# A change to a kernel

A Trainium2 kernel in raw Bass. Each change is traced through the code before it is run; then its result is given, and at the end why.

## The inputs

The reference program's inputs, by name, type and shape:

~~~text
x: float32 [1, 2048, 256]
ctx_1024: float32 [1, 1601, 256]
mask_BxSxS2_ik1: int32 [1, 2048, 1601]
L0_attn_wq: float32 [256, 256]
L0_attn_w_down: float32 [256, 128]
L0_attn_wk_up: float32 [128, 256]
L0_attn_wv_up: float32 [128, 256]
L0_attn_wo: float32 [256, 256]
L0_xattn_Wq: float32 [1024, 256]
L0_xattn_bq: float32 [1024]
L0_xattn_Wk: float32 [1024, 256]
L0_xattn_bk: float32 [1024]
L0_xattn_Wv: float32 [1024, 256]
L0_xattn_bv: float32 [1024]
L0_xattn_Wo: float32 [256, 1024]
L0_xattn_bo: float32 [256]
L0_ffn_weight: float32 [256, 256]
L0_ffn_ln_gamma: float32 [256]
L0_ffn_ln_beta: float32 [256]
~~~

## The kernel

This version passes the check below. Parts that the changes do not touch are left out, as marked.

~~~python
from contextlib import ExitStack
import concourse.bass as bass
from concourse import mybir
F32 = mybir.dt.float32
BF16 = mybir.dt.bfloat16
I32 = mybir.dt.int32
U32 = mybir.dt.uint32
ALU = mybir.AluOpType
ACT = mybir.ActivationFunctionType
AX_X = mybir.AxisListType.X
ReduceOp = bass.bass_isa.ReduceOp
P = 128
T, E = 2048, 256
EC = E // P
H, D = 16, 16
HALF = D // 2
TILES = T // P
BLK = 512
NB = T // BLK
TPB = BLK // P
PAGE = 64
G = 4
NG = H // G
VW = D + 1
LN_EPS = 1e-5
ATTN_SCALE = float(D) ** -0.5
Q_PIECES = [0, 0, 0, 1, 1, 2]
K_PIECES = [0, 1, 2, 0, 1, 0]
TERM_ROWS = D * len(Q_PIECES)
SHIFT_ROWS = 2
SHIFTED = TERM_ROWS + SHIFT_ROWS
STACK = SHIFTED + TPB
# ... lines 33 to 40 left out
def banks(psum, first, n=1):
    return psum[:, first * BLK:(first + n) * BLK]
def load_stack(dma, io, q_rows, k_rows, b, loaded):
    row = H * BLK
    d = [io["pieces"][s, b] for s in range(2)]
    for n, rows in ((0, 3), (1, 2), (2, 1)):
        at = sum(D * Q_PIECES.count(m) for m in range(n))
        src = bass.AP(d[0].tensor, d[0].offset + n * D * row, [[0, rows], [row, D], [1, row]])
        dma.dma_start(q_rows[at:at + D * rows, :, :].rearrange("p h t -> p (h t)"), src).then_inc(loaded, 16)
    for at, rows in ((0, 3), (3, 2), (5, 1)):
# ... lines 51 to 56 stand in the diff
        src = bass.AP(table.tensor, 0, [[BLK, STACK - TERM_ROWS], [0, H], [1, BLK]]).bitcast(BF16)
        dma.dma_start(rows[TERM_ROWS:STACK, :, :], src).then_inc(loaded, 16)
def front_views(q_stacks):
    room = (("cw_q", HC, E + 1), ("wo", EC, E), ("b_k", HC, 1), ("b_v", HC, 1), ("cw_o", 5, E)), \
           (("cw_k", HC, E), ("cw_v", HC, E)), \
           (("ctx_t", EC, S2), ("cw_o_rest", HC - 5, E))
    views = {}
    for stack, names in zip(q_stacks, room):
        flat, at = stack[:, :, :].rearrange("p h t -> p (h t)").bitcast(F32), 0
# ... lines 66 to 71 left out
def max_units(b):
    units = [[(h, r, c, BLK, 0)] for c in range(b) for r in range(TPB) for h in range(G)]
    for r in range(TPB):
        keys = P * (r + 1)
        per = BLK // keys
        per = per if G % per == 0 else 1
        units += [[(h + n, r, b, keys, n * keys) for n in range(per)] for h in range(0, G, per)]
    return units
def self_attention(nc, ctx, io, keep, psum):
    def sb(name, shape, dt=F32):
        return ctx.enter_context(nc.sbuf_tensor(name, shape, dt))
    def sem(name):
        return ctx.enter_context(nc.semaphore(name))
    x, ident, v_all, attn = keep["x"], keep["ident"], keep["v_all"], keep["attn"]
    q_stack, k_stack = keep["q_stack"], keep["k_stack"]
    v_group = sb("v_group", [P, TILES, G, VW])
    probs = sb("probs", [P, 2, G, BLK])
    out_t = sb("out_t", [P, NG, BLK])
    part_max = sb("part_max", [P, G, TPB, NB])
    neg_max = sb("neg_max", [P, G * TPB])
    shift = sb("shift", [G * TPB, SHIFT_ROWS, P], BF16)
    rsum = sb("rsum", [P, TPB, G])
# ... lines 94 to 96 left out
    rot, rest = (whole(q_stack[2]).bitcast(F32)[:, n * half:(n + 1) * half].rearrange("p (u t) -> p u t", u=4)
                 for n in range(2))
    prod_a, prod_b = (whole(q_stack[3]).bitcast(F32)[:, n * half:(n + 1) * half].rearrange("p (u t) -> p u t", u=4)
                      for n in range(2))
    piece = [whole((k_stack[2], k_stack[2], k_stack[3])[n])[:, n % 2 * 2 * half:(n % 2 + 1) * 2 * half]
             .rearrange("p (r u t) -> p r u t", r=2, u=4) for n in range(3)]
    xn_t = whole(k_stack[3]).bitcast(F32)[:, half:2 * half].rearrange("p (r c t) -> p r c t", r=2, c=EC)
# ... lines 104 to 109 left out
    stats = sb("stats", [P, TILES, 6])
    mv = sb("mv", [P, TILES, 2])
    var = sb("var", [P, TILES])
    rstd = sb("rstd", [P, TILES])
    minus_half = sb("minus_half", [P, TPB])
    eps = sb("eps", [P, TPB])
    x_bank = [banks(psum, 0), banks(psum, 1)]
    lat_bank = banks(psum, 2)
    v_bank = [banks(psum, 2), banks(psum, 3)]
    qk_bank = [[banks(psum, 4), banks(psum, 5)], [banks(psum, 6), banks(psum, 7)]]
# ... lines 120 to 126 stand in the diff
    const_ready = sem("const_ready")
    stats_done = sem("stats_done")
    mv_done = sem("mv_done")
    var_done = sem("var_done")
    rstd_done = sem("rstd_done")
    xn_ready = sem("xn_ready")
    xt_ready = sem("xt_ready")
    xt_copied = sem("xt_copied")
    lat_ready = sem("lat_ready")
    lat_copied = sem("lat_copied")
    v_ready = sem("v_ready")
    v_copied = sem("v_copied")
    qk_ready = sem("qk_ready")
    prod_done = sem("prod_done")
    rot_done = sem("rot_done")
# ... lines 142 to 148 stand in the diff
    m_read = sem("m_read")
    neg_max_done = sem("neg_max_done")
    shift_done = sem("shift_done")
    shift_sent = sem("shift_sent")
    prefetched = sem("prefetched")
    s_ready = sem("s_ready")
    exp_done = sem("exp_done")
    v_staged = sem("v_staged")
    pv_done = sem("pv_done")
# ... lines 158 to 162 left out
    steps = [TPB * (b + 1) for b in range(NB)]
    order = [(b, g) for b in range(NB) for g in range(NG)]
    stream = []
    for k, (b, _) in enumerate(order):
# ... lines 167 to 170 left out
    def cut(k):
        if k + 2 >= len(order):
            return len(stream)
        b, g = order[k + 2]
        return stream.index(("unit", k + 2, 0)) + AHEAD[b][min(g, 1)] + 1
    parts = [stream[:cut(-1)]]
    for k, (b, g) in enumerate(order):
        part = stream[cut(k - 1):cut(k)]
        done = {NG - 2: [k - 2, k - 1] + ([k - 3] if b else []), NG - 1: [k - 1]}.get(g, [])
        for n, kk in enumerate(sorted(done)):
# ... lines 181 to 189 left out
    LOOPED = NG - 2
    def entries_of(b, g):
        static = isinstance(g, int)
        k = b * NG + (g if static else 0)
        for at, (what, kk, n) in enumerate(parts[k + 1]):
# ... lines 195 to 200 left out
    def s_base(b, g):
        return g * steps[b] + NG * sum(steps[:b])
    def index(b, g):
        return g + NG * b
    def first_col(b, s):
        return max(0, s - TPB * b) * P
    def following(b, g):
        if not isinstance(g, int) or g + 1 < NG:
            return b, g + 1
        return (b + 1, 0) if b + 1 < NB else None
    def chunks_before(b, g):
        return g * (b + 1) + NG * sum(range(b + 1))
    def groups(engine, b, body):
        with engine.Fori(0, LOOPED) as g:
            body(b, g)
        for g in range(LOOPED, NG):
            body(b, g)
    with nc.Block() as block:
# ... lines 219 to 239 stand in the diff
                                                  ("cw_v", "Wv", 0, HC), ("cw_o", "WoT", 0, 5),
                                                  ("cw_o_rest", "WoT", 5, HC)):
                    src = io[source].rearrange("(c p) e -> p c e", p=P)[:, first:last, :]
                    sp.dma_start(into[name][:, :, 0:E], src).then_inc(prefetched, 16)
                sp.dma_start(into["ctx_t"], io["ctxT"].rearrange("(c p) s -> p c s", p=P)).then_inc(prefetched, 16)
                with nc.allow_non_contiguous_dma(reason="bias vectors by partition"):
                    for name, source in (("cw_q", "bq"), ("b_k", "bk"), ("b_v", "bv")):
# ... lines 247 to 265 stand in the diff
        def _(pool):
            nc.gpsimd.memset(minus_half[:, :], -0.5).then_inc(const_ready, 1)
            nc.gpsimd.memset(eps[:, :], LN_EPS).then_inc(const_ready, 1)
            nc.gpsimd.memset(v_all[:, :, :, D:VW], 1.0).then_inc(const_ready, 1)
            pool.wait_ge(const_ready, 3)
            def norm(tb):
                tiles = slice(tb * TPB, (tb + 1) * TPB)
                pool.wait_ge(mv_done, tb * TPB + TPB)
                nc.gpsimd.tensor_tensor(var[:, tiles], mv[:, tiles, 1], eps[:, :], ALU.add).then_inc(var_done, 1)
                pool.wait_ge(var_done, tb + 1)
                nc.gpsimd.tensor_tensor(rstd[:, tiles], var[:, tiles], minus_half[:, :], ALU.pow)\
                    .then_inc(rstd_done, 1)
            def rotate(tb):
                for u in range(4):
                    pool.wait_ge(prod_done, tb * 8 + 2 * u + 2)
                    if tb:
                        pool.wait_ge(piece_done[0], (tb - 1) * 4 + u + 1)
                        pool.wait_ge(rest_done, (tb - 1) * 4 + u + 1)
                    op = ALU.add if u % 2 else ALU.subtract
# ... lines 285 to 291 stand in the diff
                    nc.gpsimd.tensor_tensor(piece[2][:, tb % 2, u, :], rest[:, u, :], piece[1][:, tb % 2, u, :],
                                            ALU.subtract).then_inc(piece_done[2], 1)
# ... lines 294 to 303 stand in the diff
            pool.wait_ge(v_copied, 2 * NB)
            for b in range(NB):
                for c in range(b + 1):
                    if 0 < b and c < b:
                        pool.wait_ge(pv_done, s_base(b, 0) - steps[b - 1] + (c + 1) * TPB)
                    stage(b, 0, c)
                with pool.Fori(1, NG) as g:
                    for c in range(b + 1):
                        pool.wait_ge(pv_done, s_base(b, g) + ((c + 1) * TPB - steps[b]))
                        stage(b, g, c)
        @block.vector
        def _(dve):
            def measure(tb):
                for k in range(TPB):
                    nc.vector.bn_stats(out=stats[:, tb * TPB + k, :], in_=x[:, tb * TPB + k, :])\
                        .then_inc(stats_done, 1)
                dve.wait_ge(stats_done, tb * TPB + TPB)
                for k in range(TPB):
                    nc.vector.bn_aggr(out=mv[:, tb * TPB + k, :], in_=stats[:, tb * TPB + k, :]).then_inc(mv_done, 1)
# ... lines 323 to 328 left out
            def turn_by_angle(tb, s):
                dve.wait_ge(qk_ready, tb * 2 + s + 1)
                even, odd = qk_bank[s]
                for u, a, b in ((2 * s, cos, sin), (2 * s + 1, sin, cos)):
                    if tb:
                        dve.wait_ge(rot_done, (tb - 1) * 4 + u + 1)
                    nc.vector.tensor_tensor(prod_a[:, u, :], even, a[:, tb, :], ALU.mult).then_inc(prod_done, 1)
                    nc.vector.tensor_tensor(prod_b[:, u, :], odd, b[:, tb, :], ALU.mult).then_inc(prod_done, 1)
            def remainder(tb):
                for u in range(4):
                    if tb:
                        dve.wait_ge(piece_done[2], (tb - 1) * 4 + u + 1)
# ... lines 341 to 360 stand in the diff
                    dve.wait_ge(m_ready, at + 1)
                    if what == "unit":
                        if n == 0:
                            dve.wait_ge(neg_max_done, index(b, g))
                        unit = units[b][n]
                        h, r, c, keys, _ = unit[0]
                        m = len(unit)
                        src = bank[:, 0:m * keys].rearrange("p (m k) -> p m k", m=m)
                        nc.vector.tensor_reduce(part_max[:, h:h + m, r, c:c + 1], src, axis=AX_X,
# ... lines 370 to 374 left out
                    elif what == "turn":
                        dve.wait_ge(shift_sent, index(b, g) * 16 * SHIFT_ROWS)
                        rows = bank[0:G * TPB, 0:P]
                        nc.vector.tensor_copy(shift[:, 0, :], rows).then_inc(shift_done, 1)
                        dve.wait_ge(shift_done, index(b, g) * 2 + 1)
                        nc.vector.tensor_tensor(shift[:, 1, :], rows, shift[:, 0, :],
                                                ALU.subtract).then_inc(shift_done, 1)
                        dve.wait_ge(shift_done, index(b, g) * 2 + 2)
                        dve.sem_inc(m_read, 1)
                    else:
                        if index(b, g):
                            dve.wait_ge(out_done, index(b, g))
                        view = bank.rearrange("p (r h w) -> p r h w", r=TPB, h=G)
                        nc.vector.reciprocal(rsum[:, :, :], view[:, :, :, D]).then_inc(rsum_done, 1)
                        dve.wait_ge(rsum_done, index(b, g) + 1)
                        dst = attn[:, TPB * b:TPB * (b + 1), g * G * D:(g + 1) * G * D]
                        nc.vector.tensor_tensor(dst.rearrange("p r (h d) -> p r h d", h=G), view[:, :, :, 0:D],
                                                rsum[:, :, :].unsqueeze(3).to_broadcast([P, TPB, G, D]),
                                                ALU.mult).then_inc(out_done, 1)
                        dve.wait_ge(out_done, index(b, g) + 1)
# ... lines 395 to 400 left out
        def _(act):
            nc.scalar.dma_start(w_q, io["wq"].rearrange("(c p) e -> p c e", p=P)).then_inc(w_loaded, 16)
            nc.scalar.dma_start(w_lat, io["w_down"].rearrange("(c p) e -> p c e", p=P)).then_inc(w_loaded, 16)
            nc.scalar.dma_start(w_k, io["wk_up"]).then_inc(w_loaded, 16)
            nc.scalar.dma_start(w_v, io["wv_up"]).then_inc(w_loaded, 16)
            for tb in range(NB):
                for name, tile in (("cos", cos), ("sin", sin)):
                    src = bass.AP(io[name].tensor, tb * BLK, [[T, HALF], [0, H], [1, BLK]])
                    nc.scalar.dma_start(tile[:, tb, :], src).then_inc(rope_loaded[tb], 16)
            def take(tb):
                for c in range(EC):
                    act.wait_ge(xt_ready, tb * EC + c + 1)
                    if tb >= 2:
                        act.wait_ge(qk_ready, (tb - 2) * 2 + 1)
                        act.wait_ge(lat_ready, tb - 1)
                    nc.scalar.activation(xn_t[:, tb % 2, c, :], x_bank[c], ACT.Copy).then_inc(xt_copied, 1)
            def latent(tb):
                act.wait_ge(lat_ready, tb + 1)
                if tb:
# ... lines 420 to 457 stand in the diff
                if not isinstance(n, int) or n >= 2:
                    act.wait_ge(pv_done, n - 1)
                for h in range(G):
                    act.wait_ge(s_ready, n * G + h + 1)
                    nc.scalar.activation(probs[:, s % 2, h, col:BLK], s_bank[h][:, col:BLK], ACT.Exp,
# ... lines 463 to 475 stand in the diff
        @block.tensor
        def _(pe):
            def turn(tb):
                pe.wait_ge(xn_ready, tb * TPB + TPB)
                if tb:
                    pe.wait_ge(xt_copied, tb * EC)
                for c in range(EC):
                    for k in range(TPB):
                        last = nc.tensor.transpose(x_bank[c][:, k * P:(k + 1) * P],
                                                   xn[:, tb * TPB + k, c * P:(c + 1) * P], ident[:, :])
                    last.then_inc(xt_ready, 1)
            def queries(tb):
                pe.wait_ge(xt_copied, tb * EC + EC)
                if tb:
                    pe.wait_ge(prod_done, tb * 8 - 4)
                for n in range(2):
                    for c in range(EC):
                        last = nc.tensor.matmul(qk_bank[0][n], w_q[:, c, n * P:(n + 1) * P],
                                                xn_t[:, tb % 2, c, :], start=c == 0, stop=c == EC - 1)
# ... lines 495 to 506 stand in the diff
                for n in range(2):
# ... lines 508 to 513 stand in the diff
                    if k % 2:
                        last.then_inc(v_ready, 1)
            def maxima(entries):
                for what, b, g, n, at, since_last, bank in entries:
                    if since_last is not None:
                        pe.wait_ge(m_read, at + (1 - since_last))
                    if what == "unit":
                        for h, r, c, keys, col in units[b][n]:
                            out = bank[:, col:col + keys]
                            rows = STACK if c == b else TERM_ROWS
                            last = nc.tensor.matmul(out, q_stack[b][0:rows, g * G + h, r * P:(r + 1) * P],
                                                    k_stack[c][0:rows, g * G + h, 0:keys], start=True, stop=True)
                        last.then_inc(m_ready, 1)
                    elif what == "turn":
                        pe.wait_ge(neg_max_done, index(b, g) + 1)
                        nc.tensor.transpose(bank[0:G * TPB, 0:P], neg_max[:, :], ident[:, :]).then_inc(m_ready, 1)
                    else:
                        pe.wait_ge(o_copied, index(b, g) + 1)
                        for r in range(TPB):
                            last = nc.tensor.transpose(bank[:, r * P:(r + 1) * P], out_t[:, g, r * P:(r + 1) * P],
                                                       ident[:, :])
# ... lines 535 to 537 left out
            def scores(b, g, s, h):
                n = s_base(b, g) + s
                col = first_col(b, s)
                if not isinstance(n, int) or n:
                    pe.wait_ge(exp_done, (n - 1) * G + h + 1)
                rows = STACK if s >= TPB * b else SHIFTED
                nc.tensor.matmul(s_bank[h][:, col:BLK],
                                 k_stack[s // TPB][0:rows, g * G + h, (s % TPB) * P:(s % TPB + 1) * P],
                                 q_stack[b][0:rows, g * G + h, col:BLK], start=True, stop=True).then_inc(s_ready, 1)
            def weigh(b, g, s):
                n = s_base(b, g) + s
                col = first_col(b, s)
                pe.wait_ge(exp_done, n * G + G)
                if s % TPB == 0:
                    pe.wait_ge(v_staged, chunks_before(b, g) + s // TPB + 1)
                if s == 0:
                    pe.wait_ge(o_copied, index(b, g))
                for h in range(G):
                    last = nc.tensor.matmul(o_bank[32 * h:32 * h + VW, col:BLK], v_group[:, s, h, :],
                                            probs[:, s % 2, h, col:BLK], start=s == 0, stop=s == steps[b] - 1)
                last.then_inc(pv_done, 1)
            def group(b, g):
                entries = list(entries_of(b, g))
                pairs = [((b, g), s) for s in range(1, steps[b])]
                if following(b, g):
                    pairs.append((following(b, g), 0))
                weights = [BLK - first_col(where[0], s) for where, s in pairs]
                done = 0
                for i, (where, s) in enumerate(pairs):
                    if s == 0:
                        due = max([done] + [n + 1 for n, e in enumerate(entries) if e[0] == "turn"])
                        maxima(entries[done:due])
                        done = due
                        pe.wait_ge(shift_sent, (index(*where) + 1) * 16 * SHIFT_ROWS)
                    for h in range(G):
                        scores(*where, s, h)
                        due = len(entries) * (sum(weights[:i]) + weights[i] * (h + 1) / (G + 1)) // sum(weights)
                        maxima(entries[done:int(due)])
                        done = max(done, int(due))
                    weigh(b, g, s - 1 if s else steps[b] - 1)
                    due = len(entries) * sum(weights[:i + 1]) // sum(weights)
                    maxima(entries[done:due])
                    done = max(done, due)
                if not following(b, g):
                    weigh(b, g, steps[b] - 1)
# ... lines 583 to 607 stand in the diff
    def sb(name, shape, dt=F32):
        return ctx.enter_context(nc.sbuf_tensor(name, shape, dt))
    def sem(name):
        return ctx.enter_context(nc.semaphore(name))
    x, attn, ident = keep["x"], keep["attn"], keep["ident"]
    ctx_t, w_qk, bias_c, v_out = keep["ctx_t"], keep["w_qk"], keep["bias_c"], keep["v_out"]
    x2_t, row_fill, w_tern = keep["x2_t"], keep["row_fill"], keep["w_tern"]
    front = front_views(keep["q_stack"])
# ... lines 616 to 678 left out
    with nc.Block() as block:
        @block.sync
        def _(sp):
            sp.dma_start(b_o[:, :], bass.AP(io["bo"].tensor, 0, [[0, P], [1, E]])).then_inc(b_o_loaded, 16)
            sp.dma_start(ffn_w[:, :, :], io["ffn_w"].rearrange("(c p) e -> p c e", p=P)).then_inc(ffn_w_loaded, 16)
        @block.gpsimd
        def _(pool):
# ... lines 686 to 688 left out
            def stage(tb):
                pool.wait_ge(a_ready, tb * EC)
                nc.gpsimd.tensor_copy(attn_s[:, :, :], attn[:, bass.ds(tb * TPB, TPB), :]).then_inc(staged, 1)
            def norm(tb):
# ... lines 693 to 698 left out
                tiles = x[:, bass.ds(tb * TPB, TPB), :]
                bias = row_b[:, :].unsqueeze(1).to_broadcast([P, TPB, E])
                nc.gpsimd.tensor_tensor(tiles, tiles, bias, ALU.add).then_inc(bias_added, 1)
            stage(0)
            with pool.Fori(0, NB - 1) as tb:
# ... lines 704 to 709 left out
        def _(dve):
            def add(tb):
                for k in range(2):
                    dve.wait_ge(y_ready, tb * 2 + k + 1)
                    tiles = x[:, bass.ds(tb * TPB + 2 * k, 2), :]
                    nc.vector.tensor_tensor(tiles, y_bank[k].rearrange("p (t e) -> p t e", t=2), tiles,
                                            ALU.add).then_inc(x_added, 1)
            def norm(tb):
# ... lines 718 to 738 left out
                nc.vector.tensor_scalar(row_fill[:, bass.ds(tb * TPB, TPB)], dots[:, :], -1.0, X_FILL,
# ... lines 740 to 748 left out
            with dve.Fori(1, NB) as tb:
# ... lines 750 to 765 left out
        def _(act):
            def take(n):
                act.wait_ge(w_ready, n + 1)
                bank = w_bank[n % 2]
                if n < V_FIRST:
                    dst = {2: w_qk[:, 0, :], 3: w_qk[:, 1, :], 4: w_vo[:, 0, :], 5: w_vo[:, 1, :],
                           6: bias_c[:, :]}[n]
                    last = nc.scalar.activation(dst, bank[:, 0:EC if n == 6 else E], ACT.Copy)
                else:
                    for m, j in enumerate(v_tiles(n)):
                        rows = keys_of(j)
                        last = nc.scalar.activation(v_out[0:rows, j, :], bank[0:rows, m * E:(m + 1) * E], ACT.Copy)
                last.then_inc(w_copied, 1)
            def turn_attn(tb):
                act.wait_ge(y_ready, tb * 2)
                for c in range(EC):
                    act.wait_ge(a_ready, tb * EC + c + 1)
                    nc.scalar.activation(attn_t[:, c, :], a_bank[c], ACT.Copy).then_inc(a_copied, 1)
            def turn_norm(tb):
                for c in range(EC):
                    act.wait_ge(n_ready, tb * EC + c + 1)
                    nc.scalar.activation(x2_t[:, c, tb, :], n_bank[c], ACT.Copy).then_inc(n_copied, 1)
            steps = {"turn": turn_attn, "norm": turn_norm, "job": lambda n: take(n) if n >= 2 else None,
                     "output": lambda tb: None}
            for what, n in ORDER:
                steps[what](n)
        @block.tensor
        def _(pe):
# ... lines 794 to 797 left out
            def job(n):
# ... lines 799 to 819 left out
                else:
                    pe.wait_ge(w_copied, 4)
                    for m, j in enumerate(v_tiles(n)):
# ... lines 823 to 826 left out
            def turn(tb):
                pe.wait_ge(staged, tb + 1)
                pe.wait_ge(a_copied, tb * EC)
                for c in range(EC):
                    for k in range(TPB):
                        last = nc.tensor.transpose(a_bank[c][:, k * P:(k + 1) * P], attn_s[:, k, c * P:(c + 1) * P],
                                                   ident[:, :])
# ... lines 834 to 844 left out
            def normed(tb):
                pe.wait_ge(xn_ready, tb * TPB + TPB)
                pe.wait_ge(n_copied, tb * EC)
                for c in range(EC):
                    for k in range(TPB):
                        last = nc.tensor.transpose(n_bank[c][:, k * P:(k + 1) * P], xn[:, k, c * P:(c + 1) * P],
                                                   ident[:, :])
                    last.then_inc(n_ready, 1)
            steps = {"turn": turn, "output": output, "norm": normed, "job": job}
            for what, n in ORDER:
                steps[what](n)
def cross(nc, ctx, io, keep, psum):
    def sb(name, shape, dt=F32):
        return ctx.enter_context(nc.sbuf_tensor(name, shape, dt))
    def sem(name):
        return ctx.enter_context(nc.semaphore(name))
    x, ident = keep["x"], keep["ident"]
# ... lines 862 to 920 left out
    PAIRS = TILES // 2
    def pairs(engine, body, first=None):
        with engine.Fori(0, PAIRS - 1) as k:
# ... lines 924 to 927 left out
    with nc.Block() as block:
        @block.sync
        def _(sp):
            sp.dma_start(gamma[:, :], bass.AP(io["gamma"].tensor, 0, [[0, P], [1, E]])).then_inc(rows_loaded, 16)
            sp.dma_start(beta[:, :], bass.AP(io["beta"].tensor, 0, [[0, P], [1, E]])).then_inc(rows_loaded, 16)
            masks = io["mask"].rearrange("(t p) s -> t p s", p=P)
            for h in range(2):
                sp.dma_start(mask[:, h, :], masks[h]).then_inc(mask_loaded[h], 16)
            with sp.Fori(0, PAIRS - 1) as k:
                for h in range(2):
                    sp.wait_ge(e_taken, 2 * k + h + 1)
                    sp.dma_start(mask[:, h, :], masks[2 * k + (h + 2)]).then_inc(mask_loaded[h], 16)
        @block.gpsimd
        def _(pool):
            nc.gpsimd.memset(zeros[:, :], 0.0).then_inc(set_done, 1)
            for n, value in enumerate((LN_EPS, FFN_LN_EPS, -0.5)):
                nc.gpsimd.memset(consts[:, n:n + 1], value).then_inc(set_done, 1)
            pool.wait_ge(set_done, 4)
            def body(i, h, last):
                if not last:
                    pool.wait_ge(t_ready, i * NCH)
                    nc.gpsimd.tensor_tensor(e[:, 1 - h, :], zeros[:, :],
                                            row_fill[:, bass.ds(i + 1, 1)].to_broadcast([P, S2]),
# ... lines 951 to 970 left out
                nc.gpsimd.tensor_tensor(x3[:, bass.ds(i, 1), :].rearrange("p o e -> p (o e)"), zg[:, :], beta[:, :], ALU.add).then_inc(xn3_done, 1)
# ... lines 972 to 977 left out
        def _(dve):
            def take(i, h):
                dve.wait_ge(mask_loaded[h], (i - h) * 8 + 16)
                dve.wait_ge(filled, i + 1)
                dve.wait_ge(e_ready, i + 1)
                dve.sem_inc(waits_met, 1)
                nc.vector.copy_predicated(e[:, h, :], mask[:, h, :], e_bank).then_inc(e_taken, 1)
                dve.wait_ge(e_taken, i + 1)
                nc.vector.tensor_reduce(neg[:, h:h + 1], e[:, h, :], axis=AX_X, op=ALU.max).then_inc(max_done, 1)
                dve.wait_ge(max_done, 2 * i + 1)
                nc.vector.tensor_scalar(neg[:, h:h + 1], neg[:, h:h + 1], -X_SCALE, None,
                                        ALU.mult).then_inc(max_done, 1)
            def body(i, h, last):
                for n, (j, m) in enumerate(CHUNKS):
# ... lines 992 to 997 left out
                if not last:
                    take(i + 1, 1 - h)
# ... lines 1000 to 1017 left out
                nc.vector.tensor_reduce(abs_max[:, bass.ds(i, 1)], x3[:, i, :], axis=AX_X, op=ALU.max,
                                        apply_absolute_value=True).then_inc(abs_done, 1)
            take(0, 0)
            pairs(dve, body)
        @block.scalar
        def _(act):
# ... lines 1024 to 1032 left out
            def body(i, h, last):
                if not last:
                    prepare(i + 1, 1 - h)
                for n, (j, m) in enumerate(CHUNKS):
                    if n % 2 == 0:
                        act.wait_ge(y_ready, i)
                        act.wait_ge(t_ready, i * NCH + n + 1)
                        nc.scalar.activation(p_t[:, j:j + m, :].rearrange("p j q -> p (j q)"),
                                             t_bank[n % 3][:, 0:m * P], ACT.Copy).then_inc(t_copied_a, 1)
# ... lines 1042 to 1047 left out
            for tb in range(NB):
                for c in range(EC):
                    act.wait_ge(x3_turned, tb * EC + c + 1)
                    nc.scalar.activation(x3_t[:, c, tb, :], x_bank[tb][c], ACT.Copy).then_inc(x3_copied, 1)
        @block.tensor
        def _(pe):
            def score(i, h):
                pe.wait_ge(qc_copied, i * EC)
                pe.wait_ge(e_taken, i)
                for c in range(EC):
                    for k in range(EC):
                        last = nc.tensor.matmul(q_bank[:, c * P:(c + 1) * P], w_qk[:, k, c * P:(c + 1) * P],
                                                x2_t[:, k, :, :].rearrange("p b t -> p (b t)")[:, bass.ds(i * P, P)],
# ... lines 1061 to 1069 left out
            def body(i, h, last):
# ... lines 1071 to 1073 left out
                for n, (j0, m) in enumerate(CHUNKS):
                    if n == 3:
                        pe.wait_ge(t_copied_a, i * (NCH - NCH // 2) + 1)
                    for j in range(j0, j0 + m):
                        keys = P if j < S2_TILES - 1 else S2_TAIL
                        last_t = nc.tensor.transpose(t_bank[n % 3][0:keys, (j - j0) * P:(j - j0 + 1) * P],
                                                     e[:, h, j * P:j * P + keys], ident[:, :])
                    last_t.then_inc(t_ready, 1)
                pe.wait_ge(x_added, i)
                for n, (j0, m) in enumerate(CHUNKS):
# ... lines 1084 to 1087 left out
                    for j in range(j0, j0 + m):
                        keys = P if j < S2_TILES - 1 else S2_TAIL
                        mm = nc.tensor.matmul(y_bank[:, 0:E], p_t[0:keys, j, :], v_out[0:keys, j, :],
# ... lines 1091 to 1094 left out
            for tb in range(NB):
                if tb == 0:
                    pe.wait_ge(t_copied_a, TILES * (NCH - NCH // 2))
                    pe.wait_ge(t_copied_v, TILES * (NCH // 2))
                    pe.wait_ge(e_taken, TILES)
# ... lines 1100 to 1102 left out
                for c in range(EC):
                    for k in range(TPB):
                        last = nc.tensor.transpose(x_bank[tb][c][:, k * P:(k + 1) * P],
                                                   x3[:, tb * TPB + k, c * P:(c + 1) * P], ident[:, :])
                    last.then_inc(x3_turned, 1)
def feed(nc, ctx, io, keep, psum):
    def sb(name, shape, dt=F32):
        return ctx.enter_context(nc.sbuf_tensor(name, shape, dt))
    def sem(name):
        return ctx.enter_context(nc.semaphore(name))
# ... lines 1113 to 1130 left out
    with nc.Block() as block:
        @block.sync
        def _(sp):
            out = io["out"].rearrange("(b t p) e -> b p t e", p=P, t=TPB)
            for tb in range(NB):
                sp.wait_ge(y_added, tb * TPB + TPB)
                sp.dma_start(out[tb], y[:, tb % 2, :, :]).then_inc(y_sent[tb % 2], 16)
            for n in range(2):
                sp.wait_ge(y_sent[n], 16 * NB // 2)
        @block.gpsimd
        def _(pool):
# ... lines 1142 to 1144 left out
        def _(dve):
# ... lines 1146 to 1173 left out
        def _(act):
            act.wait_ge(factor_done, 4)
            for tb in range(NB):
                if tb >= 2:
                    act.wait_ge(xq_done, tb - 1)
                nc.scalar.activation(scaled[:, tb % 2, :, :], x3_t[:, :, tb, :], ACT.Copy,
                                     scale=to_q[:, :]).then_inc(scaled_done, 1)
        @block.tensor
        def _(pe):
# ... lines 1183 to 1193 left out
def build(nc, io):
    with ExitStack() as outer:
        def sb(name, shape, dt=F32):
            return outer.enter_context(nc.sbuf_tensor(name, shape, dt))
        psum = outer.enter_context(nc.psum_tensor("psum", [P, 8 * BLK], F32))
        keep = {"x": sb("x_sb", [P, TILES, E]), "ident": sb("ident", [P, P])}
        with ExitStack() as own:
            def sbo(name, shape, dt=F32):
                return own.enter_context(nc.sbuf_tensor(name, shape, dt))
            keep["attn"] = sbo("attn", [P, TILES, E])
            first_stacks = [sbo(f"q_stack{b}", [P, H, BLK], BF16) for b in range(NB - 1)]
            with ExitStack() as early:
                def sbe(name, shape, dt=F32):
                    return early.enter_context(nc.sbuf_tensor(name, shape, dt))
                keep["v_all"] = sbe("v_all", [P, TILES, H, VW])
                keep["q_stack"] = first_stacks + [sbe(f"q_stack{NB - 1}", [P, H, BLK], BF16)]
                keep["k_stack"] = [sbe(f"k_stack{b}", [P, H, BLK], BF16) for b in range(NB)]
                with ExitStack() as ctx:
                    self_attention(nc, ctx, io, keep, psum)
            keep["q_stack"] = first_stacks
            keep["x2_t"] = sbo("x2_t", [P, EC, NB, BLK])
            keep["row_fill"] = sbo("row_fill", [P, TILES])
            keep["ctx_t"] = front_views(keep["q_stack"])["ctx_t"]
# ... lines 1217 to 1221 left out
            keep["abs_max"] = sbo("abs_max", [P, TILES])
            with ExitStack() as ctx:
                fold(nc, ctx, io, keep, psum)
            keep["x3"] = keep["attn"]
            keep["x3_t"] = sbo("x3_t", [P, EC, NB, BLK])
            with ExitStack() as ctx:
                cross(nc, ctx, io, keep, psum)
# ... lines 1229 to 1249 left out
def kernel(x, ctx_1024, mask_BxSxS2_ik1, L0_attn_wq, L0_attn_w_down, L0_attn_wk_up, L0_attn_wv_up, L0_attn_wo,
# ... lines 1251 to 1269 left out
    io = {name: nc.dram_tensor("in_" + name, a.shape, mybir.dt.from_np(a.dtype), kind="ExternalInput").ap()
          for name, a in arrays.items()}
    io["pieces"] = nc.dram_tensor("pieces", (2, NB, 3, 2, P, BLK), BF16, kind="Internal").ap()
    io["out"] = nc.dram_tensor("out", (T, E), F32, kind="ExternalOutput").ap()
# ... lines 1274 to 1276 left out
~~~

## The check

Each version is built for the chip and then run in the instruction-level simulator with its race detector on. The run must end, and the outputs must be finite and agree with the reference within bounds. A version can fail by a data race, a semaphore race, a deadlock, NaN or inf, wrong values, a read of memory that it has not written, or a refusal by the build. The simulator fills memory that was never written with NaN and refuses most reads of bytes that still belong to an earlier tile. The race detector takes semaphore waits and drains, with what follows from them, as order. Queue order serves between TensorE's matmuls and transposes, except in the row-tile case below; on another engine it does not order a compute instruction's write after an earlier compute instruction's read, whatever the distance. It also counts as data races, when nothing orders them, two engines on one PSUM bank and 32-partition quadrant, reads included; two matmuls from different row tiles of one tiling mode into one bank and quadrant; and two Pool instructions in which different Q7 cores both read or both write the same 16 partitions, the cores being counted from each operand's start partition. A wait on an engine's compute instruction covers its earlier compute instructions. Most reads of SBUF or PSUM bytes last written under another tensor's name are refused, padding included.

## Change 1, to the kernel above

~~~diff
--- before.py
+++ after.py
@@ -51,6 +51,9 @@
         src = bass.AP(d[1].tensor, d[1].offset, [[row, D * rows], [1, row]])
         dst = k_rows[D * at:D * (at + rows), :, :].rearrange("p h t -> p (h t)")
         dma.dma_start(dst, src).then_inc(loaded, 16)
+def copies(order_of, n):
+    return [j for j, m in enumerate(order_of) if m == n]
+PLACED = [16 * 2 * (Q_PIECES.count(n) + K_PIECES.count(n)) for n in range(3)]
 def load_extra_rows(dma, io, q_rows, k_rows, loaded):
     for name, rows in (("q_extra", q_rows), ("k_extra", k_rows)):
         table = io[name]
@@ -120,7 +123,7 @@
     s_bank = [banks(psum, h) for h in range(G)]
     o_bank = banks(psum, 4)
     m_bank = [banks(psum, n) for n in (5, 6, 7)]
-    x_loaded = [sem("x_loaded_first"), sem("x_loaded_others")]
+    x_loaded = [sem(f"x_loaded{b}") for b in range(NB)]
     ident_loaded = sem("ident_loaded")
     w_loaded = sem("w_loaded")
     rope_loaded = [sem(f"rope_loaded{b}") for b in range(NB)]
@@ -142,7 +145,8 @@
     rest_done = sem("rest_done")
     piece_done = [sem(f"piece_done{n}") for n in range(3)]
     piece_sent = [sem(f"piece_sent{n}") for n in range(3)]
-    stack_loaded = [sem(f"stack_loaded{b}") for b in range(NB)]
+    placed = [[sem(f"placed{b}_{n}") for n in range(3)] for b in range(2)]
+    stack_loaded = [sem(f"stack_loaded{b}") for b in range(2, NB)]
     extra_loaded = [sem(f"extra_loaded{b}") for b in range(NB)]
     o_cleared = sem("o_cleared")
     m_ready = sem("m_ready")
@@ -219,21 +223,36 @@
         @block.sync
         def _(sp):
             x_tiles = io["x"].rearrange("(t p) e -> p t e", p=P)
-            sp.dma_start(x[:, 0:TPB, :], x_tiles[:, 0:TPB, :]).then_inc(x_loaded[0], 16)
-            sp.dma_start(ident[:, :], io["ident"]).then_inc(ident_loaded, 16)
-            sp.dma_start(x[:, TPB:TILES, :], x_tiles[:, TPB:TILES, :]).then_inc(x_loaded[1], 16)
+            for tb in range(NB):
+                tiles = slice(tb * TPB, (tb + 1) * TPB)
+                sp.dma_start(x[:, tiles, :], x_tiles[:, tiles, :]).then_inc(x_loaded[tb], 16)
+                if tb == 0:
+                    sp.dma_start(ident[:, :], io["ident"]).then_inc(ident_loaded, 16)
             for b in range(2):
                 load_extra_rows(sp, io, q_stack[b], k_stack[b], extra_loaded[b])
-            for tb in range(NB):
+            for tb in range(2):
+                for n in range(3):
+                    for u in range(4):
+                        sp.wait_ge(piece_done[n], tb * 4 + u + 1)
+                        stack, order_of = ((q_stack, Q_PIECES), (k_stack, K_PIECES))[u // 2]
+                        for j in copies(order_of, n):
+                            row = D * j + HALF * (u % 2)
+                            sp.dma_start(stack[tb][row:row + HALF, :, :], piece[n][:, tb % 2, u, :])\
+                                .then_inc(placed[tb][n], 16)
+            for tb in range(2, NB):
                 for n in range(3):
                     for s in range(2):
                         sp.wait_ge(piece_done[n], tb * 4 + 2 * s + 2)
                         sp.dma_start(io["pieces"][s, tb, n].rearrange("u p t -> p u t"),
                                      piece[n][:, tb % 2, 2 * s:2 * s + 2, :]).then_inc(piece_sent[n], 16)
-                for n in range(3):
-                    sp.wait_ge(piece_sent[n], 32 * (tb + 1))
-                if tb < 2:
-                    load_stack(sp, io, q_stack[tb], k_stack[tb], tb, stack_loaded[tb])
+            for n in range(3):
+                sp.wait_ge(placed[1][n], PLACED[n])
+                sp.wait_ge(piece_sent[n], 32 * (NB - 2))
+            sp.wait_ge(prod_done, 8 * NB)
+            sp.wait_ge(v_ready, 2 * NB)
+            for b in range(2, NB):
+                load_extra_rows(sp, io, q_stack[b], k_stack[b], extra_loaded[b])
+                load_stack(sp, io, q_stack[b], k_stack[b], b, stack_loaded[b - 2])
             def prefetch():
                 into = front_views(keep["q_stack"])
                 for name, source, first, last in (("wo", "wo", 0, EC), ("cw_q", "Wq", 0, HC), ("cw_k", "Wk", 0, HC),
@@ -247,19 +266,9 @@
                         src = io[source].rearrange("(c p o) -> p c o", p=P, o=1)
                         dst = into[name][:, :, E:E + 1] if name == "cw_q" else into[name]
                         sp.dma_start(dst, src).then_inc(prefetched, 16)
-            def send_shift(b, g):
-                sp.wait_ge(shift_done, index(b, g) * 2 + 2)
-                for n in range(SHIFT_ROWS):
-                    dst = q_stack[b][TERM_ROWS + n:TERM_ROWS + n + 1, bass.ds(g * G, G), :]
-                    sp.dma_start(dst, shift[:, n, :]).then_inc(shift_sent, 16)
-            for b in range(NB - 1):
-                with sp.Fori(0, NG) as g:
-                    send_shift(b, g)
-            for g in range(NG):
-                if g == 2:
-                    sp.wait_ge(pv_done, s_base(NB - 1, 0))
-                    prefetch()
-                send_shift(NB - 1, g)
+            sp.wait_ge(pv_done, s_base(NB - 1, 0))
+            sp.wait_ge(shift_sent, 16 * SHIFT_ROWS * (NG * (NB - 1) + 2))
+            prefetch()
             sp.wait_ge(shift_sent, 16 * SHIFT_ROWS * NG * NB)
             sp.wait_ge(prefetched, 16 * 10)
         @block.gpsimd
@@ -285,7 +294,7 @@
                     nc.gpsimd.tensor_tensor(rot[:, u, :], prod_a[:, u, :], prod_b[:, u, :], op).then_inc(rot_done, 1)
             def last_piece(tb):
                 if tb >= 2:
-                    pool.wait_ge(piece_sent[2], 32 * (tb - 1))
+                    pool.wait_ge(placed[tb - 2][2], PLACED[2])
                 for u in range(4):
                     pool.wait_ge(rest_done, tb * 4 + u + 1)
                     pool.wait_ge(piece_done[1], tb * 4 + u + 1)
@@ -294,10 +303,8 @@
             for tb in range(NB):
                 norm(tb)
             for tb in range(NB):
-                if tb:
-                    last_piece(tb - 1)
                 rotate(tb)
-            last_piece(NB - 1)
+                last_piece(tb)
             def stage(b, g, c):
                 nc.gpsimd.tensor_copy(v_group[:, c * TPB:(c + 1) * TPB, :, :],
                                       v_all[:, c * TPB:(c + 1) * TPB, bass.ds(g * G, G), :]).then_inc(v_staged, 1)
@@ -341,20 +348,16 @@
                     dve.wait_ge(piece_done[0], tb * 4 + u + 1)
                     nc.vector.tensor_tensor(rest[:, u, :], rot[:, u, :], piece[0][:, tb % 2, u, :],
                                             ALU.subtract).then_inc(rest_done, 1)
-            dve.wait_ge(x_loaded[0], 16)
-            measure(0)
-            dve.wait_ge(x_loaded[1], 16)
-            for tb in range(1, NB):
+            for tb in range(NB):
+                dve.wait_ge(x_loaded[tb], 16)
                 measure(tb)
             for tb in range(NB):
                 norm(tb)
             for tb in range(NB):
                 dve.wait_ge(rope_loaded[tb], 32)
                 turn_by_angle(tb, 0)
-                if tb:
-                    remainder(tb - 1)
                 turn_by_angle(tb, 1)
-            remainder(NB - 1)
+                remainder(tb)
             nc.vector.memset(o_bank, 0.0).then_inc(o_cleared, 1)
             def maxima(entries):
                 for what, b, g, n, at, _, bank in entries:
@@ -420,38 +423,37 @@
                     act.wait_ge(qk_ready, tb * 2)
                     act.wait_ge(v_ready, tb * 2)
                 nc.scalar.activation(lat_t, lat_bank, ACT.Copy).then_inc(lat_copied, 1)
-            def values(tb):
-                for k in range(2):
-                    act.wait_ge(v_ready, tb * 2 + k + 1)
-                    src = v_bank[k].rearrange("p (n h d) -> p n h d", n=2, h=H)
-                    first = tb * TPB + 2 * k
-                    nc.scalar.activation(v_all[:, first:first + 2, :, 0:D], src, ACT.Copy).then_inc(v_copied, 1)
-            def cut(tb, n):
+            def values(tb, k):
+                act.wait_ge(v_ready, tb * 2 + k + 1)
+                src = v_bank[k].rearrange("p (n h d) -> p n h d", n=2, h=H)
+                first = tb * TPB + 2 * k
+                nc.scalar.activation(v_all[:, first:first + 2, :, 0:D], src, ACT.Copy).then_inc(v_copied, 1)
+            def cut(tb, n, u):
                 src, made = ((rot, rot_done), (rest, rest_done))[n]
-                if tb >= 2:
-                    act.wait_ge(piece_sent[n], 32 * (tb - 1))
-                for u in range(4):
-                    act.wait_ge(made, tb * 4 + u + 1)
-                    nc.scalar.activation(piece[n][:, tb % 2, u, :], src[:, u, :], ACT.Copy).then_inc(piece_done[n], 1)
+                if tb >= 2 and u == 0:
+                    act.wait_ge(placed[tb - 2][n], PLACED[n])
+                act.wait_ge(made, tb * 4 + u + 1)
+                nc.scalar.activation(piece[n][:, tb % 2, u, :], src[:, u, :], ACT.Copy).then_inc(piece_done[n], 1)
             take(0)
             latent(0)
-            take(1)
-            values(0)
-            for tb in range(NB):
-                cut(tb, 0)
+            for tb in range(NB):
+                if tb + 1 < NB:
+                    take(tb + 1)
+                cut(tb, 0, 0)
+                values(tb, 0)
+                cut(tb, 0, 1)
+                values(tb, 1)
+                cut(tb, 0, 2)
                 if tb + 1 < NB:
                     latent(tb + 1)
-                    if tb + 2 < NB:
-                        take(tb + 2)
-                    values(tb + 1)
-                cut(tb, 1)
-            for n in range(3):
-                act.wait_ge(piece_sent[n], 32 * NB)
-            act.wait_ge(prod_done, 8 * NB)
-            act.wait_ge(v_ready, 2 * NB)
-            for b in (2, 3):
-                load_extra_rows(nc.scalar, io, q_stack[b], k_stack[b], extra_loaded[b])
-                load_stack(nc.scalar, io, q_stack[b], k_stack[b], b, stack_loaded[b])
+                cut(tb, 0, 3)
+                for u in range(4):
+                    cut(tb, 1, u)
+            def send_shift(b, g):
+                act.wait_ge(shift_done, index(b, g) * 2 + 2)
+                for n in range(SHIFT_ROWS):
+                    dst = q_stack[b][TERM_ROWS + n:TERM_ROWS + n + 1, bass.ds(g * G, G), :]
+                    nc.scalar.dma_start(dst, shift[:, n, :]).then_inc(shift_sent, 16)
             def step(b, g, s):
                 n = s_base(b, g) + s
                 col = first_col(b, s)
@@ -463,13 +465,18 @@
                                          scale=ATTN_SCALE).then_inc(exp_done, 1)
             def group(b, g):
                 for s in range(1, steps[b]):
+                    if s == steps[b] - 2 and not (isinstance(g, int) and g == NG - 1):
+                        send_shift(*following(b, g))
                     step(b, g, s)
                 if following(b, g):
+                    if isinstance(g, int) and g == NG - 1:
+                        send_shift(*following(b, g))
                     step(*following(b, g), 0)
                 act.wait_ge(pv_done, s_base(b, g) + steps[b])
                 if b:
                     act.wait_ge(o_turned, index(b, g) - NG + 1)
                 nc.scalar.activation(out_t[:, g, :], o_bank, ACT.Copy).then_inc(o_copied, 1)
+            send_shift(0, 0)
             step(0, 0, 0)
             for b in range(NB):
                 groups(act, b, group)
@@ -495,12 +502,12 @@
                 last.then_inc(qk_ready, 1)
             def latents(tb):
                 if tb:
-                    pe.wait_ge(v_copied, tb * 2)
+                    pe.wait_ge(v_copied, tb * 2 - 1)
                 for c in range(EC):
                     last = nc.tensor.matmul(lat_bank, w_lat[:, c, :], xn_t[:, tb % 2, c, :],
                                             start=c == 0, stop=c == EC - 1)
                 last.then_inc(lat_ready, 1)
-            def keys_and_values(tb):
+            def keys(tb):
                 pe.wait_ge(lat_copied, tb + 1)
                 if tb:
                     pe.wait_ge(prod_done, tb * 8)
@@ -508,6 +515,9 @@
                     last = nc.tensor.matmul(qk_bank[1][n], w_k[:, n * P:(n + 1) * P],
                                             lat_t, start=True, stop=True)
                 last.then_inc(qk_ready, 1)
+            def values(tb):
+                if tb:
+                    pe.wait_ge(v_copied, tb * 2)
                 for k in range(TPB):
                     last = nc.tensor.matmul(v_bank[k // 2][:, (k % 2) * E:(k % 2 + 1) * E],
                                             lat_t[:, k * P:(k + 1) * P], w_v, start=True, stop=True)
@@ -583,25 +593,33 @@
             pe.wait_ge(ident_loaded, 16)
             pe.wait_ge(w_loaded, 64)
             turn(0)
-            for tb in range(NB):
-                queries(tb)
-                latents(tb)
+            queries(0)
+            latents(0)
+            for tb in range(NB):
                 if tb + 1 < NB:
                     turn(tb + 1)
-                keys_and_values(tb)
+                keys(tb)
+                values(tb)
+                if tb + 1 < NB:
+                    latents(tb + 1)
+                    queries(tb + 1)
             pe.wait_ge(o_cleared, 1)
             pe.wait_ge(v_copied, 2 * NB)
-            for b in range(1):
+            def stack_in(b):
                 pe.wait_ge(extra_loaded[b], 32)
-                pe.wait_ge(stack_loaded[b], 96)
+                if b >= 2:
+                    pe.wait_ge(stack_loaded[b - 2], 96)
+                else:
+                    for n in range(3):
+                        pe.wait_ge(placed[b][n], PLACED[n])
+            stack_in(0)
             maxima(entries_of(0, -1))
             pe.wait_ge(shift_sent, 16 * SHIFT_ROWS)
             for h in range(G):
                 scores(0, 0, 0, h)
             for b in range(NB):
                 if b + 1 < NB:
-                    pe.wait_ge(extra_loaded[b + 1], 32)
-                    pe.wait_ge(stack_loaded[b + 1], 96)
+                    stack_in(b + 1)
                 groups(pe, b, group)
             maxima(entries_of(NB, 0))
 def fold(nc, ctx, io, keep, psum):
~~~

### Trace

1. The hunks in order.
- `copies`, `PLACED`: row slots per piece and DMA totals.
- `x_loaded`: one semaphore per block of four tiles.
- `placed[2][3]` is new; `stack_loaded` shrinks to blocks 2 and 3.
- SP: x in four DMAs; pieces of blocks 0, 1 go SBUF to SBUF into `q_stack`/`k_stack`; blocks 2, 3 still pass through `io["pieces"]`; stacks 2, 3 are loaded on SP; `send_shift` leaves SP; `prefetch` gets new waits.
- Pool: `last_piece(tb)` directly after `rotate(tb)`, with a `placed` wait.
- DVE: per-block `measure`; `remainder(tb)` in its own block.
- ACT: `values` and `cut` split and interleaved; ACT issues the shift DMAs.
- PE: `latents` waits for one copy less; keys and values split; `latents(tb+1)` precedes `queries(tb+1)`; `stack_in`.

2. `PLACED`. n=0: Q has 3 copies and K 3, so 16·2·6 = 192. The SP loop issues 3 DMAs for each of u=0..3, so 12·16 = 192. n=1: 8 DMAs, 128. n=2: 4 DMAs, 64. Every waiter uses the full total of its own semaphore, so partial increments cannot meet a wait.

3. Are rows and values right? `cos` is read as `[[T, HALF], [0, H], [1, BLK]]`, so partition p is d·16+h. The destination `stack[tb][row:row + HALF, :, :]` walks d, h, t, the same order over 8·16·512 elements. The old path stored (u, p, t) and read rows of H·BLK, which gives row 8·(u%2)+d; `row = D * j + HALF * (u % 2)` agrees. `copies(Q,1)` = [3,4] and `copies(K,0)` = [0,3,5] match the old layout. Unlike shapes in one DMA already stand in `send_shift` (16×128 into 1×4×512). The destination steps partitions in dim 0 only, which the Trainium skill's DMA page requires. Correct.

4. Piece slot reuse. `cut(2,0,0)` overwrites slot 0 of piece[0] after `placed[0][0]` reaches 192. DVE's read of it ended before `rest_done` 4, which ACT met in `cut(0,1,3)`. For piece[1], Pool's read in `last_piece(0)` precedes `piece_done[2]`, which `remainder(1)` and `remainder(2)` need before the `rest_done` that `cut(2,1,u)` awaits. piece[2] is read only by DMAs and guarded by `placed[tb - 2][2]`. Closed.

5. PE order: `latents(1)` runs before `queries(1)`, and only the latter waits on `xt_copied`. Is xn_t read before it is written? `latents(1)` waits for `v_copied` 1, raised by `values(0,0)`, which follows `take(1)` on ACT. A wait on a compute instruction covers earlier compute instructions of that engine. Middle: `latents(2)` waits 3, from `values(1,0)`, after `take(2)`. Last: 5, from `values(2,0)`, after `take(3)`. The wait holds in every trip.

6. Bank 2 is both `lat_bank` and `v_bank[0]`. `latents(tb+1)` waits `2·tb+1`, so `values(tb,0)` has read bank 2; bank 3 may still be read, and is another bank. `values(tb+1)` overwrites bank 2 after `lat_copied` and bank 3 after `pe.wait_ge(v_copied, tb * 2)`. `lat_t` is rewritten after `qk_ready` and `v_ready` of the earlier block. No collision.

7. Deadlock in the front stage? For tb=0: `cut(0,0,0)` needs `queries(0)`; `values(0,0)` needs `keys(0)` and `values(0)`, which need `latent(0)`, already run. `latent(1)` needs `latents(1)`, which needs `v_copied` 1, already given. `cut(0,0,3)` then allows `remainder(0)`, `cut(0,1,u)` and `last_piece(0)`. In a middle trip `queries(2)` needs `prod_done` 12, from `turn_by_angle(1,0)`, which follows `remainder(0)`. At tb=3 `take(4)` and `latent(4)` are skipped, as `latents(4)` is on PE. No cycle. SP's `placed` DMAs wait only on `piece_done`.

8. Is scratch overwritten early by stacks 2 and 3? SP has passed `piece_done[2]` 16, which through Pool covers the last `rest`, `rot` and `piece` reads. `piece_sent[n]` is two blocks × two DMAs × 16 = 64 = `32 * (NB - 2)`. `placed[1]` covers block 1's DMA reads; `placed[0]` was met on ACT and Pool before the block 2 pieces. `v_ready` 8 covers PE's reads of xn_t, and `prod_done` 32 the products. `load_stack` reads only DRAM blocks 2, 3, both written. Closed.

9. Readers of the stacks. `stack_in(0)` and `stack_in(1)` wait all three `placed` totals and `extra_loaded`; 2 and 3 wait six DMAs, 96. `stack_in(b+1)` stands before `groups(pe, b, group)`, which first reaches block b+1 entries. DVE's memset of bank 4 follows the `piece_done[0]` 16 wait, and so its own earlier reads through Pool. Closed.

10. Shift DMAs: each group once? (0,0) is up front; g=0,1,2 send g+1; g=3 sends (b+1,0); the last sends none: 16 groups. Can `shift_sent` ≥ 448 be met by group 15's increments? DVE's turn for index 14 waits `14·32` = 448 before rewriting `shift`, so no later DMA exists. `prefetch` also waits for `pv_done` through block 2, hence PE's stack 0 to 2 reads. Closed.

11. Can ACT's new wait block PE? In g<3, ACT waits for the next group's `shift_done` before step `steps[b]-2`. PE then stops at `scores` of `steps[b]-1`, which needs that step's exp. The turn must therefore be emitted by the end of pair `steps[b]-2`; the fallback at `s == 0` comes too late for it.

12. Shares. b=0: weights 384, 256, 128, 512; 640/1280 is half. Units: 1+2+4+4 = 11, so twelve entries with the turn, and the turn's index must be at most 5 for g=0. b=1: 2688/3328, 81%. b=3: 6784/7424, 91%. `parts[k+1]` starts `AHEAD + 1` units into the next group, so the turn lies about at 11 − (AHEAD+1) plus any delay. The values of `AHEAD` and the lines that put the turn into the stream are left out, so this cannot be decided. An `AHEAD` of 5 or more with no delay suffices. For g=3 the wait comes after the last step, where PE's fallback issues the turn without needing further exps: no cycle there.

13. Other coupling: `out` entries need `o_copied` of earlier groups, which ACT issued before the current group. DVE's turn needs only PE and the prior `shift_sent`. Nothing else holds `shift_done`.

14. Weighing. Layout, counts, front-stage order and bank use all hold. The riskiest new read is `latents(tb+1)` on xn_t, closed by `pe.wait_ge(v_copied, tb * 2 - 1)` with `take(tb + 1)` ahead of `values(tb, 0)`. One possible fault remains: a hang in block 0 if the turn lies past the first half of the entries, which no printed line establishes. The separate treatment of g=3 fits a stream in which the other turns come early. The forecast is a pass, with deadlock as the alternative.

Verdict before the run: it passes the check (chance of passing: 70 in 100).

### Result

The version deadlocked.

~~~text
DeadlockException: Deadlock detected!
simulate(): machine quiescent with 39 timeline(s) still parked — deadlock:
  core 0 I-10799: parked on SemWait { wait: SyncWait { sync_type: semaphore, id: 154, ant_name: Some("pv_done"), wait_mode: sem_ge_reg, wait_value: None, wait_reg: Some("Pool_tmp_468") }, receive_overhead_ns: 8 }
  core 0 I-194: parked on SemWait { wait: SyncWait { sync_type: semaphore, id: 149, ant_name: Some("shift_sent"), wait_mode: sem_ge_imm, wait_value: Some(512), wait_reg: None }, receive_overhead_ns: 0 }
  core 0 I-2066: parked on SemWait { wait: SyncWait { sync_type: semaphore, id: 145, ant_name: Some("m_ready"), wait_mode: sem_ge_imm, wait_value: Some(587), wait_reg: None }, receive_overhead_ns: 7 }
  core 0 I-3872: parked on SemWait { wait: SyncWait { sync_type: semaphore, id: 148, ant_name: Some("shift_done"), wait_mode: sem_ge_imm, wait_value: Some(32), wait_reg: None }, receive_overhead_ns: 4 }
  core 0 I-9062: parked on SemWait { wait: SyncWait { sync_type: semaphore, id: 152, ant_name: Some("exp_done"), wait_mode: sem_ge_imm, wait_value: Some(569), wait_reg: None }, receive_overhead_ns: 29 }
[cut]
~~~

## Trying a fix

PE's `exp_done` 569 is `scores(3, 2, 15, 0)`: n = 96 + 32 + 15 = 143, and 142·4 + 1 = 569. ACT's `shift_done` 32 is `send_shift(3, 3)`, placed before step 14 by the change's `if s == steps[b] - 2` line. SP's final wait on `shift_sent` is 512. DVE waits for `m_ready` 587 of 592; only the `out` entries of groups 14 and 15 follow part 14, so its last four entries are missing. Since `cut(14)` returns `len(stream)`, no later units follow group 15's turn; it likely lies among those four. PE has emitted only 6784/7424 of that part. Step 12 looked at block 0, not at this end. ACT must finish steps 14 and 15 before waiting for this turn. Only group (3, 2) needs the late placement that g=3 already has.

~~~diff
--- before.py
+++ after.py
@@ -465,10 +465,11 @@
                                          scale=ATTN_SCALE).then_inc(exp_done, 1)
             def group(b, g):
+                late = isinstance(g, int) and (g == NG - 1 or (b == NB - 1 and g == NG - 2))
                 for s in range(1, steps[b]):
-                    if s == steps[b] - 2 and not (isinstance(g, int) and g == NG - 1):
+                    if s == steps[b] - 2 and not late:
                         send_shift(*following(b, g))
                     step(b, g, s)
                 if following(b, g):
-                    if isinstance(g, int) and g == NG - 1:
+                    if late:
                         send_shift(*following(b, g))
                     step(*following(b, g), 0)
~~~

ACT now runs steps 14 and 15 of group (3, 2) first, so PE reaches `s == 0`, emits the turn and waits for `shift_sent` 512, which ACT can then supply. Each group's shift is still sent once, and DVE's wait for 480 still orders the last increments. Earlier groups ran through their waits in the failing run. The remaining risk is a fault in the later sections or a race that the deadlock hid. Chance of passing: 86 in 100.

The patched version passed the check.

The pass confirms that moving this one shift breaks the ring; the patched version was not run on a chip. "ACT must finish steps 14 and 15" is too strong: the scores of s=15, `weigh` of 14 and the flush at `if s == 0` need only the exps of step 14. The patch cures the fault, and it also holds that shift behind step 15, which by the printed waits the ring does not require. The messages show that DVE had not finished group 15's turn: ACT lacked `shift_done` 32 while DVE waited for `m_ready` 587. How the entries of that part are ordered, and so that the turn lies among its last four, rests on left-out lines.

## Why change 1 failed

The code decides the case: a wait that ACT meets before step `steps[b] - 2` needs the turn issued before PE's scores of the following step. Before the change `send_shift` stood on SP, whose wait for `shift_done` held back no exp, so PE could always reach its flush. These are real semaphore waits in a ring, so by the code a chip would hang too (not run).

The trace in hindsight. Step 12 went wrong. It computed 91% for b=3 but took every turn to lie ahead of next-group units: "`parts[k+1]` starts `AHEAD + 1` units into the next group, so the turn lies about at 11 − (AHEAD+1)". It did not run the last part, although the printed `if k + 2 >= len(order): return len(stream)` makes k=14 the exception. Its "An `AHEAD` of 5 or more with no delay suffices" is false for the same reason: no next group's units follow group 15's turn, whatever `AHEAD` is.

Step 11 had the correct condition, and its arithmetic stands. Step 14 then named only block 0 as the danger and read the special case for g=3 as evidence about the other turns, which it is not. The block 0 suspicion is not borne out: the failing run got past that block, and the patched version keeps the early send there. The weights, semaphore totals and front-stage order recount correctly.

To carry over. When a wait moves onto an engine that also feeds the producer, test its deadline against the producer's issue schedule in every part of a software pipeline, including the last, where no next group's work lies behind the needed entry.
